# Transformer decoder layer with self-attention, cross-attention and routed experts

A Trainium2 kernel in raw Bass, and a series of changes to it. Each change is traced through the code, then its result is given.

The kernel runs self-attention and then cross-attention over 16 heads in eight groups of two, and continues with a routed expert stage; a layer norm follows each of the three. In attention the PE writes score rows into the `SR` banks, and the DVE reduces them to row maxima in `mx`. `max_turn` transposes those maxima into `M`, `split_max` splits their negatives into three bf16 parts, and the SP queue writes them back as extra rows of `Qs`. The PE then writes score columns into `ST`, the ACT engine exponentiates them into `prob`, `values` accumulates in `O`, and `o_turn` transposes the copy `osb` into `M` for `normalise`. Counting semaphores such as `_row_free`, `_mx`, `_mx_copied`, `_o_copied` and `_normed` order the engines, while the row maxima of later groups overlap the columns of the current one.

## The inputs

The reference program's inputs, by name, type and shape:

~~~text
x: float32 [1, 1024, 128]
ctx_1024: float32 [1, 6404, 128]
mask_SxS2_ik0: int32 [1024, 6404]
L0_attn_Wq: float32 [128, 128]
L0_attn_bq: float32 [128]
L0_attn_Wk: float32 [128, 8]
L0_attn_bk: float32 [8]
L0_attn_Wv: float32 [128, 8]
L0_attn_bv: float32 [8]
L0_attn_Wo: float32 [128, 128]
L0_attn_bo: float32 [128]
L0_xattn_Wq: float32 [128, 128]
L0_xattn_bq: float32 [128]
L0_xattn_Wk: float32 [128, 128]
L0_xattn_bk: float32 [128]
L0_xattn_Wv: float32 [128, 128]
L0_xattn_bv: float32 [128]
L0_xattn_Wo: float32 [128, 128]
L0_xattn_bo: float32 [128]
L0_ffn_router_w: float32 [8, 128]
L0_ffn_router_b: float32 [8]
L0_ffn_expert_w: float32 [8, 128, 128]
L0_ffn_expert_b: float32 [8, 128]
~~~

## The kernel

This version passes the check below. Parts that the changes do not touch are left out, as marked.

~~~python
from contextlib import ExitStack
from functools import partial
import concourse.bass as bass
from concourse import mybir
F32 = mybir.dt.float32
BF16 = mybir.dt.bfloat16
I32 = mybir.dt.int32
U8 = mybir.dt.uint8
ALU = mybir.AluOpType
ACT = mybir.ActivationFunctionType
AX = mybir.AxisListType
ds = bass.ds
P = 128
D = 128
Q = 1024
QT = Q // P
HEADS = 16
DH = D // HEADS
GH = 2
NG = HEADS // GH
KEYS = 6404
PAIR = 256
NP = -(-KEYS // PAIR)
KPAD = NP * PAIR
FRONT = KPAD - KEYS
NB = KPAD // P
SELF_PAIRS = Q // PAIR
MIN_PAIRS = 3
SPLIT = 3
SROWS = SPLIT * SPLIT * DH
PEN = SROWS
MAXROW = SROWS + 1
KR = MAXROW + SPLIT
CH = GH * PAIR // P
NBANK = GH * QT * PAIR // 512
E = 8
EPS = 1e-5
SCALE = float(DH) ** -0.5
PENALTY = -(2.0 ** 100)
VW = DH + 1
def decoder_layer(nc, t, out):
    ctx = ExitStack()
    with ctx:
        def sb(name, shape, dt=F32):
            return ctx.enter_context(nc.sbuf_tensor(name, shape, dt))
        def ps(name, shape):
            return ctx.enter_context(nc.psum_tensor(name, shape, F32))
        def sem(name):
            return ctx.enter_context(nc.semaphore(name))
        def dram(name, shape, dt):
            return nc.dram_tensor(name, shape, dt, kind="Internal").ap()
# ... lines 52 to 67 left out
        Kx = sb("Kx", [P, 3, GH, KPAD], BF16)
        prob = sb("prob", [P, CH, Q])
        Vs = sb("Vs", [P, Q // P, VW])
        Vx = sb("Vx", [P, NB, HEADS, VW])
        vst = sb("vst", [P, 2, GH, VW])
        real = sb("real", [P, NB])
        ctxs = sb("ctxs", [P, PAIR])
        kf = sb("kf", [P, PAIR])
        kr = sb("kr", [P, PAIR])
        vf = sb("vf", [P, 2, D])
        kp = sb("kp", [P, SPLIT, PAIR], BF16)
        gint = sb("gint", [P, QT, PAIR], I32)
        grow = sb("grow", [P, QT, PAIR], BF16)
        gcol = sb("gcol", [P, QT, PAIR], BF16)
        mx = sb("mx", [P, 2, GH * QT])
        mxt = sb("mxt", [P, GH * QT])
        negm = sb("negm", [GH * QT, P])
        negr = sb("negr", [GH * QT, P])
        mxp = sb("mxp", [GH * QT, SPLIT, P], BF16)
        osb = sb("osb", [P, 512])
        rden = sb("rden", [P, 4, 2 * GH])
        attn = sb("attn", [P, QT, D])
# ... lines 90 to 105 left out
        coefT = sb("coefT", [E, P])
        qf, qr = prob[:, 0, :], prob[:, 1, :]
        qp = prob[:, 2:4, :].bitcast(BF16)[:, :, :].rearrange("p a q -> p (a q)")[:, 0:SPLIT * Q] \
            .rearrange("p (a q) -> p a q", a=SPLIT)
        aT = prob[:, 0, :]
        kp8 = [m_[0:DH, h * 4:h * 4 + 4, :].rearrange("p a b -> p (a b)") for m_, h in ((grow, 0), (grow, 1), (gcol, 0))]
        kf8 = gint[0:DH, 0:4, :].rearrange("p a b -> p (a b)").bitcast(F32)
        kr8 = gint[0:DH, 4:8, :].rearrange("p a b -> p (a b)").bitcast(F32)
        maskI = [Kx[:, b, :, :].rearrange("p h k -> p (h k)").bitcast(I32) for b in range(2)]
        dead8 = Kx[:, 2, 0, 0:KPAD // 2].bitcast(U8)
        acc8 = Kx[:, 2, 0, KPAD // 2:KPAD].bitcast(U8)
        acc = Kx[:, 2, 1, :]
        we = Kx[:, 0, :, :].rearrange("p h k -> p (h k)")[:, 0:2 * E * D].bitcast(F32) \
            .rearrange("p (e o) -> p e o", e=E)
        qd = dram("qd", [SPLIT, D, Q], BF16)
        ksd = dram("ksd", [SPLIT * DH, Q], BF16)
        kd = dram("kd", [HEADS, SPLIT * DH, KPAD], BF16)
        tail = dram("tail", [1 + SPLIT, KPAD], BF16)
        ST = [ps(f"ST{n}", [P, Q]) for n in range(2)]
        SR = [ps(f"SR{n}", [P, 512]) for n in range(2)]
        O = ps("O", [P, 512])
        M = ps("M", [P, 512])
        sems = {n_: sem(n_) for n_ in (
            "in_x in_w cst0 cst q_out k_out k_in krow s_k_ready s_k_ev s_k_parts s_v_ready vs_ones vs_made "
            "mask_in0 mask_in1 mask_used mask_added mask_counts counted flags flag_sums steered pen_made "
            "ctx_in x_k_ready x_k_ev x_k_parts kd_out x_v_ready vf_made vx_made kx_in0 kx_in1 kx_in2 "
            "v_staged grow_in grow_ready grow_free gcol_in gcol_ready gcol_free dve_chain "
            "passed bo2 logits shifted router_exp coef coefT coefT_copied y_all y_bias f_res f_var f_std "
            "out_done stored").split()}
        for a_ in "sx":
            for n_ in ("q_ready q_parts q_in row_ready row_free mx mx_turned mx_copied mx_chain mx_parts "
                       "max_in0 max_in1 col_ready exp pv o_copied o_turned rden normed aT aT_copied y res "
                       "var std x xT xT_copied").split():
                sems[f"{a_}_{n_}"] = sem(f"{a_}_{n_}")
        def S(name):
            return sems[name]
        block = ctx.enter_context(nc.Block())
        def kstack(a, g, rows, hh, start, size):
            if a == "s":
                return Kself[0:rows, ds(start, size)]
            return Kx[0:rows, g % 3, hh, ds(start, size)]
        def loop(eng, start, end):
            if isinstance(end, int):
                yield from range(start, end)
            else:
                with eng.Fori(start, end) as i:
                    yield i
        def at(eng, value):
            return value if isinstance(value, int) else eng.snap(value)
        def wait_count(eng, semaphore, value):
            eng.wait_ge(semaphore, value)
            eng.sem_inc(S("passed"), 1)
        def pe_attention(pe, a, n, n1, general):
            rows_r = SROWS if a == "s" else SROWS + 1
            def row_bank(g, U, i, j):
                pe.wait_ge(S(a + "_row_free"), U * NBANK + (j + 1))
                hh = j // (NBANK // GH)
                for r in range(2):
                    qt = 2 * (j % (NBANK // GH)) + r
                    o = SR[j % 2][:, r * PAIR:(r + 1) * PAIR]
                    mm = nc.tensor.matmul(o, Qs[0:rows_r, GH * g + hh, qt * P:(qt + 1) * P],
                                          kstack(a, g, rows_r, hh, i * PAIR, PAIR),
                                          start=True, stop=not general, skip_group_check=True)
                    if general:
                        mm = nc.tensor.matmul(o, penI[:, :], grow[:, qt, :], start=False, stop=True,
                                              skip_group_check=True)
                mm.then_inc(S(a + "_row_ready"), 1)
            def row_begin(U):
                if general:
                    pe.wait_ge(S("grow_ready"), U + 1)
            def row_end():
                if general:
                    pe.drain().then_inc(S("grow_free"), 1)
            def column(g, T, i, c):
                b, hh = c // GH, c % GH
                pe.wait_ge(S(a + "_exp"), T * CH + (c + 1))
                if general and c == 0:
                    pe.wait_ge(S("gcol_ready"), T + 1)
                for half in range(2):
                    mm = nc.tensor.matmul(ST[c % 2][:, half * 512:(half + 1) * 512],
                                          kstack(a, g, KR, hh, i * PAIR + b * P, P),
                                          Qs[0:KR, GH * g + hh, half * 512:(half + 1) * 512],
                                          start=True, stop=not general, skip_group_check=True)
                    if general:
                        for qt in range(4 * half, 4 * half + 4):
                            mm = nc.tensor.matmul(ST[c % 2][:, qt * P:(qt + 1) * P],
                                                  gcol[:, qt, b * P:(b + 1) * P], penI[:, :],
                                                  start=False, stop=(qt % 4 == 3),
                                                  skip_group_check=True)
                mm.then_inc(S(a + "_col_ready"), 1)
                if general and c == CH - 1:
                    pe.drain().then_inc(S("gcol_free"), 1)
            def values(T, i, b, hh, back=0):
                pe.wait_ge(S(a + "_exp"), T * CH + (GH * b + hh + 3 - CH * back))
                if a == "x" and hh == 0:
                    pe.wait_ge(S("v_staged"), T * 2 + (b + 1 - 2 * back))
                for half in range(2):
                    r = 32 * (2 * hh + half)
                    v = Vs[:, 2 * i + b, :] if a == "s" else vst[:, b, hh, :]
                    mm = nc.tensor.matmul(O[r:r + VW, :], v,
                                          prob[:, GH * b + hh, half * 512:(half + 1) * 512],
                                          start=False, stop=False, skip_group_check=True)
                if hh == GH - 1:
                    mm.then_inc(S(a + "_pv"), 1)
            def clear_o(g):
                if g:
                    pe.wait_ge(S(a + "_o_copied"), g)
                nc.tensor.matmul(O[:, :], zrow[:, 0:P], zrow[:, :], start=True, stop=False,
                                 skip_group_check=True)
            def max_turn(g):
                pe.wait_ge(S(a + "_mx"), n1 * (g + 1))
                if g:
                    pe.wait_ge(S(a + "_mx_copied"), g)
                if g >= 2:
                    pe.wait_ge(S(a + "_normed"), g - 1)
                nc.tensor.transpose(M[0:GH * QT, 0:P], mx[:, g % 2, :], ident[:, :]) \
                    .then_inc(S(a + "_mx_turned"), 1)
            def o_turn(g):
                pe.wait_ge(S(a + "_o_copied"), g + 1)
                pe.wait_ge(S(a + "_mx_copied"), min(g + 2, NG))
                if g:
                    pe.wait_ge(S(a + "_normed"), g)
                for t_ in range(4):
                    mm = nc.tensor.transpose(M[:, t_ * P:(t_ + 1) * P], osb[:, t_ * P:(t_ + 1) * P],
                                             ident[:, :])
                mm.then_inc(S(a + "_o_turned"), 1)
            def loaded(g):
                if a == "x":
                    pe.wait_ge(S(f"kx_in{g % 3}"), n * (4 * 16 * (g // 3 + 1)))
            loaded(0)
            row_begin(0)
            for j in range(NBANK):
                row_bank(0, 0, 0, j)
            row_end()
            for i in loop(pe, 1, n):
                row_begin(i)
                for j in range(NBANK):
                    row_bank(0, i, i, j)
                row_end()
            loaded(1)
            row_begin(n)
            for j in range(NBANK):
                row_bank(1, n, 0, j)
                if j == 1:
                    max_turn(0)
            row_end()
            def step(g, T, i, rg, ri, first=False, last=False):
                U = at(pe, T + n + 1) if rg < NG else None
                def rows(j):
                    if rg < NG:
                        row_bank(rg, U, ri, j)
                def before(hh):
                    if not (first and g == 0):
                        values(T, (i - 1) % n if a == "s" else None, 1, hh, back=1)
                if rg < NG:
                    row_begin(U)
                rows(0)
                if first:
                    before(0), rows(1), before(1), rows(2)
                    pe.wait_ge(S(f"{a}_max_in{g % 2}"), 16 * SPLIT * (g // 2 + 1))
                    column(g, T, i, 0), rows(3), column(g, T, i, 1)
                else:
                    column(g, T, i, 0), rows(1), before(0), rows(2)
                    if last and g + 1 < NG:
                        max_turn(g + 1)
                    column(g, T, i, 1), rows(3), before(1)
                rows(4), column(g, T, i, 2)
                if first:
                    clear_o(g)
                rows(5), values(T, i, 0, 0), rows(6)
                if first and g:
                    o_turn(g - 1)
                column(g, T, i, 3), rows(7)
                if rg < NG:
                    row_end()
                values(T, i, 0, 1)
            for g in range(NG):
                T0 = at(pe, n * g)
                step(g, T0, 0, g + 1, 1, first=True)
                for i in loop(pe, 1, n1):
                    step(g, at(pe, T0 + i), i, g + 1, i + 1)
                if g + 2 < NG:
                    loaded(g + 2)
                step(g, at(pe, T0 + n1), n1, g + 2, 0, last=True)
            for hh in range(GH):
                values(at(pe, n * NG), n1 if a == "s" else None, 1, hh, back=1)
            o_turn(NG - 1)
        def act_attention(act, a, n):
            def step(T):
                for c in range(CH):
                    act.wait_ge(S(a + "_col_ready"), T * CH + (c + 1))
                    if c % GH == 0:
                        act.wait_ge(S(a + "_pv"), T * 2 + (c // GH + 1))
                    nc.scalar.activation(prob[:, c, :], ST[c % 2][:, :], ACT.Exp).then_inc(S(a + "_exp"), 1)
            def copy_o(g):
                act.wait_ge(S(a + "_pv"), n * (2 * (g + 1)) + 2)
                if g:
                    act.wait_ge(S(a + "_o_turned"), g)
                nc.scalar.copy(osb[:, :], O[:, :]).then_inc(S(a + "_o_copied"), 1)
            for g in range(NG):
                T0 = at(act, n * g)
                if g:
                    copy_o(g - 1)
                step(T0)
                with act.Fori(1, n) as i:
                    step(at(act, T0 + i))
            copy_o(NG - 1)
        def dve_attention(dve, a, n, n1):
            parts = [0]
            def row_max(g, U, j, first):
                dve.wait_ge(S(a + "_row_ready"), U * NBANK + (j + 1))
                o = mx[:, g % 2, 2 * j:2 * j + 2] if first else mxt[:, 2 * j:2 * j + 2]
                nc.vector.tensor_reduce(o, SR[j % 2][:, :].rearrange("p (r k) -> p r k", r=2), AX.X,
                                        ALU.max).then_inc(S(a + "_row_free"), 1)
            def row_later(g, U, updates):
                for j in range(NBANK):
                    row_max(g, U, j, False)
                dve.wait_ge(S(a + "_row_free"), U * NBANK + (NBANK + 2))
                nc.vector.tensor_tensor(mx[:, g % 2, :], mx[:, g % 2, :], mxt[:, :], ALU.max) \
                    .then_inc(S(a + "_mx"), 1)
                (dve.wait_ge if a == "s" else partial(wait_count, dve))(S(a + "_mx"), updates)
            def split_max(g):
                def chain(ins):
                    parts[0] += 1
                    ins.then_inc(S(a + "_mx_chain"), 1)
                    dve.wait_ge(S(a + "_mx_chain"), parts[0])
                dve.wait_ge(S(a + "_mx_turned"), g + 1)
                if g:
                    dve.wait_ge(S(f"{a}_max_in{(g - 1) % 2}"), 16 * SPLIT * ((g - 1) // 2 + 1))
                nc.vector.tensor_scalar(negm[:, :], M[0:GH * QT, 0:P], -1.0, None, ALU.mult) \
                    .then_inc(S(a + "_mx_copied"), 1)
                dve.wait_ge(S(a + "_mx_copied"), g + 1)
                chain(nc.vector.tensor_copy(mxp[:, 0, :], negm[:, :]))
                chain(nc.vector.tensor_tensor(negr[:, :], negm[:, :], mxp[:, 0, :], ALU.subtract))
                chain(nc.vector.tensor_copy(mxp[:, 1, :], negr[:, :]))
                chain(nc.vector.tensor_tensor(negm[:, :], negr[:, :], mxp[:, 1, :], ALU.subtract))
                nc.vector.tensor_copy(mxp[:, 2, :], negm[:, :]).then_inc(S(a + "_mx_parts"), 1)
                dve.wait_ge(S(a + "_mx_parts"), g + 1)
            def normalise(g):
                dve.wait_ge(S(a + "_o_turned"), g + 1)
                o = M[:, :].rearrange("p (t h f r) -> p t h f r", t=4, h=GH, f=2)
                nc.vector.reciprocal(rden[:, :, :], M[:, :].rearrange("p (t s r) -> p t s r", t=4, s=4)
                                     [:, :, :, DH]).then_inc(S(a + "_rden"), 1)
                dve.wait_ge(S(a + "_rden"), g + 1)
                rd = rden[:, :, :].rearrange("p t (h f) -> p t h f", h=GH)
                for hh in range(GH):
                    for half in range(2):
                        h0 = (GH * g + hh) * DH
                        ins = nc.vector.tensor_tensor(
                            attn[:, 4 * half:4 * half + 4, h0:h0 + DH], o[:, :, hh, half, 0:DH],
                            rd[:, :, hh, half].unsqueeze(2).to_broadcast([P, 4, DH]), ALU.mult)
                ins.then_inc(S(a + "_normed"), 1)
            dve.sem_inc(S(a + "_row_free"), 2)
            for j in range(NBANK):
                row_max(0, 0, j, True)
            for i in loop(dve, 1, n):
                row_later(0, i, i)
            for j in range(NBANK):
                row_max(1, n, j, True)
                if j == 1:
                    split_max(0)
            for g in range(NG):
                T0 = at(dve, n * g)
                done = at(dve, n1 * (g + 1))
                if g + 1 < NG:
                    row_later(g + 1, at(dve, T0 + n + 1), done + 1)
                if g:
                    normalise(g - 1)
                if g + 1 < NG:
                    for i in loop(dve, 1, n1):
                        row_later(g + 1, at(dve, T0 + n + 1 + i), done + 1 + i)
                    U = at(dve, T0 + n + n)
                    for j in range(NBANK):
                        if g + 2 < NG:
                            row_max(g + 2, U, j, True)
                        if j == 2:
                            split_max(g + 1)
            normalise(NG - 1)
        def sp_max_rows(sp, a, g):
            sp.wait_ge(S(a + "_mx_parts"), g + 1)
            for k in range(SPLIT):
                sp.dma_start(Qs[MAXROW + k:MAXROW + k + 1, GH * g:GH * (g + 1), :]
                             .rearrange("o h (t f) -> o (h t) f", f=P),
                             mxp[:, k, :]).then_inc(S(f"{a}_max_in{g % 2}"), 16)
        def split3(e, src, rest, parts, chain):
            chain(e.tensor_copy(parts[0], src))
            chain(e.tensor_tensor(rest, src, parts[0], ALU.subtract))
            chain(e.tensor_copy(parts[1], rest))
            chain(e.tensor_tensor(src, rest, parts[1], ALU.subtract))
            chain(e.tensor_copy(parts[2], src))
        def chainer(eng, name):
            n_ = [0]
            def chain(ins):
                n_[0] += 1
                ins.then_inc(S(name), 1)
                eng.wait_ge(S(name), n_[0])
            return chain
        @block.sync
        def _(sp):
            def load(dst, src, name):
                sp.dma_start(dst, src).then_inc(S(name), 16)
# ... lines 407 to 430 left out
            def stack_q(a):
                base = {"s": 0, "x": 1}[a]
                for k in range(SPLIT):
                    sp.wait_ge(S(a + "_q_parts"), 2 * k + 1)
                    load(qd[k], qp[:, k, :], "q_out")
                sp.wait_ge(S("q_out"), 48 * (base + 1))
                for k in range(SPLIT):
                    for b in range(SPLIT):
                        r = (k * SPLIT + b) * DH
                        load(Qs[r:r + DH, :, :], qd[k].rearrange("(h d) q -> d h q", d=DH), a + "_q_in")
# ... lines 441 to 445 left out
            for k in range(SPLIT):
                load(Kself[k * SPLIT * DH:(k + 1) * SPLIT * DH, :], ksd[:, :], "k_in")
            for g in range(NG):
                sp_max_rows(sp, "s", g)
            sp.wait_ge(S("steered"), 1)
# ... lines 451 to 454 left out
            with sp.Fori(0, n) as i:
                p = sp.snap(nc.s_assert_within(p0 + i, 0, NP - 1))
                wait_count(sp, S("x_v_ready"), i)
                sp.dma_start(ctxs[:, :], t["ctxT"][:, ds(p * PAIR, PAIR)]).then_inc(S("ctx_in"), 16)
                wait_count(sp, S("x_k_parts"), (i + 1) * 5)
                for b in range(SPLIT):
                    sp.dma_start(kd[:, b * DH:(b + 1) * DH, ds(i * PAIR, PAIR)], kp[:, b, :]) \
                        .then_inc(S("kd_out"), 16)
                wait_count(sp, S("kd_out"), (i + 1) * 48)
            stack_q("x")
            sp.wait_ge(S("krow"), 16 * (2 + SPLIT + 1))
            def load_k(g):
                if g >= 3:
                    wait_count(sp, S("x_pv"), n * (2 * (g - 2)) + 2)
                with sp.Fori(0, n) as i:
                    p = sp.snap(nc.s_assert_within(p0 + i, 0, NP - 1))
                    for k in range(SPLIT):
                        sp.dma_start(Kx[k * SPLIT * DH:(k + 1) * SPLIT * DH, g % 3, :, ds(i * PAIR, PAIR)],
                                     kd[GH * g:GH * (g + 1), :, ds(i * PAIR, PAIR)].rearrange("h r k -> r h k")) \
                            .then_inc(S(f"kx_in{g % 3}"), 16)
                    sp.dma_start(Kx[PEN:KR, g % 3, :, ds(i * PAIR, PAIR)],
                                 tail[:, ds(p * PAIR, PAIR)].rearrange("r (o k) -> r o k", o=1)
                                 .to_broadcast([1 + SPLIT, GH, PAIR])) \
                        .then_inc(S(f"kx_in{g % 3}"), 16)
            sp.wait_ge(S("counted"), 1)
            for g in range(3):
                load_k(g)
            for g in range(NG):
                sp_max_rows(sp, "x", g)
                if g >= 1 and g + 2 < NG:
                    load_k(g + 2)
            sp.wait_ge(S("x_normed"), NG)
            load(bo[:, :], t["bo_x"].rearrange("(o f) -> o f", o=1).to_broadcast([P, D]), "bo2")
            load(we, t["we"].rearrange("d (e o) -> d e o", e=E), "bo2")
# ... lines 489 to 493 left out
        def _(pool):
# ... lines 495 to 510 left out
            split3(g_, kf8, kr8, [kp8[b] for b in range(SPLIT)], ch)
            half = KPAD // 4
            def load_mask(q):
                if q >= 2:
                    pool.wait_ge(S("mask_used"), 4 * (q - 1))
                pool.dma_start(maskI[q % 2], t["mask"][q * P:(q + 1) * P, :]).then_inc(S(f"mask_in{q % 2}"), 16)
            load_mask(0)
            load_mask(1)
            for q in range(QT):
                pool.wait_ge(S(f"mask_in{q % 2}"), 16 * (q // 2 + 1))
                dst = acc8 if q == 0 else dead8
                for c in range(4):
                    w = slice(c * half, (c + 1) * half)
                    g_.tensor_scalar(dst[:, w], maskI[q % 2][:, w], 0.0, None, ALU.is_equal) \
                        .then_inc(S("mask_used"), 1)
                pool.wait_ge(S("mask_used"), 4 * (q + 1))
# ... lines 527 to 534 left out
            n = pool.snap(pool.value_load(steer[0:1, 1:2], min_val=MIN_PAIRS, max_val=NP))
            n1 = pool.snap(pool.value_load(steer[0:1, 3:4], min_val=MIN_PAIRS - 1, max_val=NP - 1))
            general = pool.snap(pool.value_load(steer[0:1, 2:3], min_val=0, max_val=1))
            with pool.Fori(0, n) as i:
# ... lines 539 to 542 left out
                def ch(ins):
                    k[0] += 1
                    ins.then_inc(S("x_k_parts"), 1)
                    wait_count(pool, S("x_k_parts"), c5 + k[0])
                split3(g_, kf[:, :], kr[:, :], [kp[:, b, :] for b in range(SPLIT)], ch)
            def stage_v(g, T, i, b):
                wait_count(pool, S("x_pv"), T * 2 + (b + 1))
                g_.tensor_copy(vst[:, b, :, :], Vx[:, ds(i * 2 + b, 1), GH * g:GH * (g + 1), :]
                               .rearrange("p o h d -> p (o h) d")).then_inc(S("v_staged"), 1)
            def gen_fetch(dst, view, U, i):
                wait_count(pool, S(view + "_free"), U + 1)
                pool.dma_start(gint[:, :, :], t["mask"].rearrange("(t p) k -> p t k", p=P)
                               [:, :, ds(i * PAIR, PAIR)]).then_inc(S(view + "_in"), 16)
                wait_count(pool, S(view + "_in"), U * 16 + 16)
                g_.tensor_scalar(dst[:, :, :], gint[:, :, :], 0.0, None, ALU.is_equal) \
                    .then_inc(S(view + "_ready"), 1)
                wait_count(pool, S(view + "_ready"), U + 1)
            def stream(gen):
# ... lines 561 to 566 left out
                def step(g, T, i, gr, ir):
                    if gen:
                        gen_fetch(gcol, "gcol", T, i)
                        if gr < NG:
                            gen_fetch(grow, "grow", pool.snap(T + n + 1), ir)
                    stage_v(g, T, i, 0)
                    stage_v(g, T, i, 1)
                for g in range(NG):
                    T0 = at(pool, n * g)
                    with pool.Fori(0, n1) as i:
# ... lines 577 to 583 left out
        def layer_norm(dve, a, chain):
            for q in range(QT):
                dve.wait_ge(S(a + "_res"), q + 1)
                chain(nc.vector.bn_stats(stat[:, q, :], x[:, q, :]))
                nc.vector.bn_aggr(mv[:, q, :], stat[:, q, :]).then_inc(S(a + "_var"), 1)
            dve.wait_ge(S(a + "_std"), 1)
            chain(nc.vector.reciprocal(rstd[:, :], rstd[:, :]))
        @block.vector
        def _(dve):
# ... lines 593 to 595 left out
            v.memset(Qs[64:96, :, :], 1.0).then_inc(S("cst"), 1)
            v.memset(Vs[:, :, :], 1.0).then_inc(S("vs_ones"), 1)
            def scaled_q(a, bq):
                dve.wait_ge(S(a + "_q_ready"), 1)
                dve.wait_ge(S("in_x" if a == "s" else "in_w"), 16 * (7 if a == "s" else 14))
                ch(v.tensor_scalar(qf, ST[0][:, :], bq[:, 0:1], SCALE, ALU.add, ALU.mult))
                n_ = [0]
                def c2(ins):
                    n_[0] += 1
                    ins.then_inc(S(a + "_q_parts"), 1)
                    dve.wait_ge(S(a + "_q_parts"), n_[0])
                split3(v, qf, qr, [qp[:, b, :] for b in range(SPLIT)], c2)
            dve.wait_ge(S("s_k_ready"), 1)
            v.tensor_scalar(kf8, ST[1][0:DH, :], bk_s[:, 0:1], None, ALU.add).then_inc(S("s_k_ev"), 1)
            scaled_q("s", bq_s)
            dve.wait_ge(S("s_v_ready"), 1)
# ... lines 612 to 662 left out
            with dve.Fori(0, n) as i:
                dve.wait_ge(S("x_k_ready"), i + 1)
                dve.wait_ge(S("x_k_parts"), i * 5)
                v.tensor_scalar(kf[:, :], ST[0][:, 0:PAIR], bk_x[:, 0:1], None, ALU.add).then_inc(S("x_k_ev"), 1)
                dve.wait_ge(S("x_v_ready"), i + 1)
                for b in range(2):
# ... lines 669 to 673 left out
                    v.tensor_scalar(dst[:, :, 0:DH], vf[:, b, :].rearrange("p (h d) -> p h d", d=DH),
                                    real[:, ds(blk, 1)], None, ALU.mult).then_inc(S("vx_made"), 1)
                    v.tensor_copy(dst[:, :, DH:DH + 1], real[:, ds(blk, 1)].unsqueeze(1)
                                  .to_broadcast([P, HEADS, 1])).then_inc(S("vx_made"), 1)
# ... lines 678 to 683 left out
            L = M[:, 0:QT * E].rearrange("p (t e) -> p t e", e=E)
            def bc(a):
                return a.unsqueeze(2).to_broadcast([P, QT, E])
# ... lines 687 to 718 left out
            def std(a):
                act.wait_ge(S(a + "_var"), QT)
                act.wait_ge(S("cst"), 8)
                nc.scalar.activation(rstd[:, :], mv[:, :, 1], ACT.Sqrt, bias=eps[:, 0:1]).then_inc(S(a + "_std"), 1)
# ... lines 723 to 736 left out
        def _(pe):
            mmul = nc.tensor.matmul
            pe.wait_ge(S("in_x"), 16 * 7)
            for h in range(2):
                mm = mmul(ST[1][0:DH, h * 512:(h + 1) * 512], wk_s[:, :], xT[:, h * 512:(h + 1) * 512],
                          start=True, stop=True)
            mm.then_inc(S("s_k_ready"), 1)
            def project_q(a, w):
                for h in range(2):
                    mm = mmul(ST[0][:, h * 512:(h + 1) * 512], w[:, :], xT[:, h * 512:(h + 1) * 512],
                              start=True, stop=True)
                mm.then_inc(S(a + "_q_ready"), 1)
            project_q("s", wq_s)
            for b in range(Q // P):
                mm = mmul(M[:, b * DH:(b + 1) * DH], xT[:, b * P:(b + 1) * P], wv_s[:, :], start=True, stop=True)
            mm.then_inc(S("s_v_ready"), 1)
            pe.wait_ge(S("cst"), 8)
            pe.wait_ge(S("in_w"), 16 * 14)
# ... lines 755 to 761 left out
            pe_attention(pe, "s", SELF_PAIRS, SELF_PAIRS - 1, False)
            pe.wait_ge(S("s_normed"), NG)
            pe.wait_ge(S("mask_counts"), 1)
            for j in range(NB):
                mm = mmul(M[:, j:j + 1], acc[:, j * P:(j + 1) * P], ones[:, 0:1], start=True, stop=True)
            mm.then_inc(S("counted"), 1)
            pe.wait_ge(S("flags"), 1)
            mmul(M[:, 64:64 + 2 * NB], ones[:, :], lp[:, :], start=True, stop=True)
            nc.tensor.transpose(M[0:NB, 192:192 + P], cnt[:, :], ident[:, :]).then_inc(S("flag_sums"), 1)
            pe.wait_ge(S("steered"), 1)
            n = pe.snap(pe.value_load(steer[0:1, 1:2], min_val=MIN_PAIRS, max_val=NP))
            n1 = pe.snap(pe.value_load(steer[0:1, 3:4], min_val=MIN_PAIRS - 1, max_val=NP - 1))
            general = pe.snap(pe.value_load(steer[0:1, 2:3], min_val=0, max_val=1))
            with pe.Fori(0, n) as i:
                pe.wait_ge(S("ctx_in"), i * 16 + 16)
                pe.wait_ge(S("vx_made"), i * 4)
                mmul(ST[0][:, 0:PAIR], wk_x[:, :], ctxs[:, :], start=True, stop=True).then_inc(S("x_k_ready"), 1)
                for b in range(2):
                    mm = mmul(ST[1][:, b * D:(b + 1) * D], ctxs[:, b * P:(b + 1) * P], wv_x[:, :],
                              start=True, stop=True)
                mm.then_inc(S("x_v_ready"), 1)
            def project_out(a, w):
                pe.wait_ge(S(a + "_normed"), NG)
                if a == "s":
                    pe.wait_ge(S("vx_made"), n * 4)
                for q in range(QT):
                    mm = nc.tensor.transpose(ST[0][:, q * P:(q + 1) * P], attn[:, q, :], ident[:, :])
                mm.then_inc(S(a + "_aT"), 1)
                pe.wait_ge(S(a + "_aT_copied"), 1)
                for q in range(QT):
                    mm = mmul(ST[1][:, q * D:(q + 1) * D], aT[:, q * P:(q + 1) * P], w[:, :], start=True, stop=True)
                    if q % 4 == 3:
                        mm.then_inc(S(a + "_y"), 1)
                pe.wait_ge(S(a + "_x"), QT)
                for q in range(QT):
                    mm = nc.tensor.transpose(ST[0][:, q * P:(q + 1) * P], x[:, q, :], ident[:, :])
                mm.then_inc(S(a + "_xT"), 1)
                pe.wait_ge(S(a + "_xT_copied"), 1)
            project_out("s", wo_s)
# ... lines 801 to 809 left out
            for q in range(QT):
                mm = mmul(M[:, q * E:(q + 1) * E], xT[:, q * P:(q + 1) * P], wr[:, :], start=True, stop=True)
            mm.then_inc(S("logits"), 1)
            pe.wait_ge(S("bo2"), 32)
            for q in range(QT):
                if q >= 2:
                    pe.wait_ge(S("f_res"), q - 1)
                for h in range(2):
                    mm = mmul(ST[q % 2][:, h * 512:(h + 1) * 512], xT[:, q * P:(q + 1) * P],
                              we[:, 4 * h:4 * h + 4, :].rearrange("p e o -> p (e o)"), start=True, stop=True)
                mm.then_inc(S("y_all"), 1)
                pe.wait_ge(S("coef"), 1)
                if q:
                    pe.wait_ge(S("f_res"), q)
                nc.tensor.transpose(M[0:E, 128:128 + P], lg[:, 5, q, :], ident[:, :]).then_inc(S("coefT"), 1)
                pe.wait_ge(S("coefT_copied"), q + 1)
                mmul(M[:, 256:256 + D], coefT[:, :], be[:, :], start=True, stop=True).then_inc(S("y_bias"), 1)
def kernel(**inputs):
    import numpy as np
# ... lines 829 to 846 left out
    for name, v in laid.items():
        v = np.ascontiguousarray(v)
        arrays["in_" + name] = v
        t[name] = nc.dram_tensor("in_" + name, v.shape, mybir.dt.from_np(v.dtype), kind="ExternalInput").ap()
    out = nc.dram_tensor("out_0", (Q, D), F32, kind="ExternalOutput").ap()
# ... lines 852 to 855 left out
~~~

## The check

Each version is built for the chip and then run in the instruction-level simulator with its race detector on. The run must end, and the outputs must be finite and agree with the reference within bounds. A version can fail by a data race (a PSUM bank conflict among them), a semaphore race, a deadlock, NaN or inf, wrong values, a read of memory that it has not written, or a refusal by the build. The simulator fills memory that was never written with NaN and refuses most reads of bytes that still belong to an earlier tile.

## Change 1, to the kernel above

~~~diff
--- before.py
+++ after.py
@@ -223,8 +223,6 @@
             def o_turn(g):
                 pe.wait_ge(S(a + "_o_copied"), g + 1)
                 pe.wait_ge(S(a + "_mx_copied"), min(g + 2, NG))
-                if g:
-                    pe.wait_ge(S(a + "_normed"), g)
                 for t_ in range(4):
                     mm = nc.tensor.transpose(M[:, t_ * P:(t_ + 1) * P], osb[:, t_ * P:(t_ + 1) * P],
                                              ident[:, :])
~~~

The change removes from `o_turn` the PE wait on `_normed`, leaving the waits on `_o_copied` and `_mx_copied` before the four transposes into `M`. Two things are to be checked: whether the `_mx_copied` wait places the reads of `M` by `normalise(g - 1)` before `o_turn(g)` in the groups before the last, and whether the reads of `M` by `normalise(NG - 2)` are ordered before `o_turn(NG - 1)`.

`o_turn(g)` waits for `_mx_copied` at `min(g + 2, NG)`. For g up to 6, count g + 2 is raised by `split_max(g + 1)`, which the DVE reaches in loop pass g, after `normalise(g - 1)`. It reads what `max_turn(g + 1)` wrote, and from g = 1 on the PE issues that transpose only with `_normed` at g. `o_turn(g)` stands later in the PE's stream, so the groups before the last are ordered.

For g = 7 the `min` gives 8. `split_max(7)` raises that count in DVE pass 6, while `normalise(6)` stands in pass 7. `max_turn(7)` waited for `_normed` at 6, which covers `normalise(5)`. `_o_copied` at 8 comes from `copy_o(7)`, whose waits are `_pv` and `_o_turned` at 7; `o_turn(6)` raises the latter before `normalise(6)` starts.

Group 7 issues no row bank. In self-attention its PE waits before `o_turn(7)` are on `_exp`, `_o_copied`, `_max_in1` and, in `o_turn(6)`, `_mx_copied` at 8, and none follows `normalise(6)`. The transposes of `o_turn(7)` write `M` with nothing ordering them after the reads by `normalise(6)`. The Trainium skill's PSUM page names such an overlap a bank collision.

Verdict: it fails with a data race.

Result: the version failed with a data race.

~~~text
PsumBankConflict: PSUM bank conflict (core 0): PE WRITE(M) and the earlier DVE READ(M) both use PSUM bank 7, partitions 0-31, and nothing orders them: the earlier instruction is DVE instruction #374 and engine PE is only synchronized with DVE instructions through #369. Two engines may not access one 2048-byte PSUM bank within the same 32-partition quadrant at the same time, reads included and whether or not their bytes overlap (here partitions 0-127 on DVE and 0-127 on PE): the bank is one single-ported RAM per partition and the hardware does not arbitrate. On trn2 the NEFF runs to completion and NRT reports TRAINIUM_NC_ERROR_TYPE_PSUM_COLLISION (NRT_EXEC_COMPLETED_WITH_ERR, code 1004), a colliding read can return corrupted data and a colliding Activation or DVE write is mostly dropped; measured for every pairing of a PE write, an Activation read or write and a DVE read or write in one block, clean across quadrants and across banks. Order the two with a semaphore wait, or put them on different banks. (neuron-cc's scheduler fences such pairs, in a pass concourse does not run; Tile serializes the accesses to each PSUM bank.)
[cut]
~~~

## Change 2, to the kernel above

~~~diff
--- before.py
+++ after.py
@@ -214,8 +214,6 @@
                                  skip_group_check=True)
             def max_turn(g):
                 pe.wait_ge(S(a + "_mx"), n1 * (g + 1))
-                if g:
-                    pe.wait_ge(S(a + "_mx_copied"), g)
                 if g >= 2:
                     pe.wait_ge(S(a + "_normed"), g - 1)
                 nc.tensor.transpose(M[0:GH * QT, 0:P], mx[:, g % 2, :], ident[:, :]) \
~~~

The change removes from `max_turn` the PE wait on `_mx_copied`, leaving the waits on `_mx` and, from the third group on, `_normed`. Two things are to be checked: whether the `_mx` count awaited by `max_turn(g)` is reached only after `split_max(g - 1)` has read `M`, and whether every read of `M` by an earlier `normalise` is complete before that transpose.

`max_turn(g)` waits for `_mx` at `n1 * (g + 1)`. Each group contributes `n1` increments, one per `row_later`, which is 3 in self-attention. When the DVE enters `split_max(g - 1)`, groups 0 to g - 1 have given `n1 * g`. The increments of group g come from `row_later(g, ...)`, which stands after `split_max(g - 1)` in the DVE's stream. Inside `split_max` the DVE reads `M` with one `tensor_scalar` and then stops at `dve.wait_ge(S(a + "_mx_copied"), g + 1)`. Every increment above `n1 * g` therefore comes after that read has completed, and the awaited count lies `n1` above it.

`o_turn(g - 2)` fills `M` in the first step of group g - 1, and `max_turn(g)` runs in the last step of that group. The latest earlier reader is thus `normalise(g - 2)`, and the wait for `_normed` at g - 1 counts exactly through it. The increment sits on the last of its four multiplies; the DVE waits for the reciprocal itself, and the Trainium skill's PSUM page gives VectorE a strict FIFO queue. For g = 0 and 1 no `o_turn` of this attention has yet run.

Verdict: it passes the check.

Result: the version passed the check.

## Change 3, to the kernel above

~~~diff
--- before.py
+++ after.py
@@ -245,9 +245,10 @@
             loaded(1)
             row_begin(n)
             for j in range(NBANK):
+                if j == 2:
+                    max_turn(0)
+                    pe.wait_ge(S(a + "_mx_copied"), 1)
                 row_bank(1, n, 0, j)
-                if j == 1:
-                    max_turn(0)
             row_end()
             def step(g, T, i, rg, ri, first=False, last=False):
                 U = at(pe, T + n + 1) if rg < NG else None
~~~

The change places `max_turn(0)` just ahead of `row_bank(1, n, 0, 2)` and adds a PE wait there for `_mx_copied` to reach 1. Two things are to be checked: whether the DVE reaches the `_mx_copied` increment in `split_max(0)` using only row banks the PE has already issued, and whether `mx[:, 0, :]` is complete when `max_turn(0)` reads it.

In self-attention n is 4, and `row_bank(1, 4, 0, 1)` waits for `_row_free` at 34: the 2 initial increments plus the 32 reductions of group 0, whose banks are all issued. The DVE then runs `row_max(1, 4, 0, True)` and `row_max(1, 4, 1, True)`, which wait for `_row_ready` at 33 and 34, both issued before the new wait. At `if j == 1` it enters `split_max(0)`, which needs `_mx_turned` at 1 from the `max_turn(0)` just issued; `if g:` skips the DMA wait. Its first `tensor_scalar` raises `_mx_copied` to 1. Row bank j = 2 is needed only after that, so the PE's wait ends. Cross-attention has the same order with its own n.

`row_max(0, 0, j, True)` writes two columns of `mx[:, 0, :]` for each of eight j, all 16. Each `row_later` waits until its eight reductions have raised `_row_free`, takes the maximum in place and raises `_mx`. `max_turn(0)` waits for `n1`, so all three updates in self-attention are in. The first-pair reductions of group 1 write `mx[:, 1, :]`, the other slot, and its later ones write `mxt`.

Verdict: it passes the check.

Result: the version passed the check.

## Change 4, on top of change 3

This one passes the check and is taken as given; later changes start from it.

~~~diff
--- before.py
+++ after.py
@@ -122,9 +122,12 @@
         kd = dram("kd", [HEADS, SPLIT * DH, KPAD], BF16)
         tail = dram("tail", [1 + SPLIT, KPAD], BF16)
         ST = [ps(f"ST{n}", [P, Q]) for n in range(2)]
+        SR_BANK = (0, 1, 2, 0, 1, 2, 0, 1)
+        SR_BACK = (2, 2, 4, 3, 3, 3, 3, 3)
         SR = [ps(f"SR{n}", [P, 512]) for n in range(2)]
         O = ps("O", [P, 512])
         M = ps("M", [P, 512])
+        SR.append(M)
         sems = {n_: sem(n_) for n_ in (
             "in_x in_w cst0 cst q_out k_out k_in krow s_k_ready s_k_ev s_k_parts s_v_ready vs_ones vs_made "
             "mask_in0 mask_in1 mask_used mask_added mask_counts counted flags flag_sums steered pen_made "
@@ -158,11 +161,11 @@
         def pe_attention(pe, a, n, n1, general):
             rows_r = SROWS if a == "s" else SROWS + 1
             def row_bank(g, U, i, j):
-                pe.wait_ge(S(a + "_row_free"), U * NBANK + (j + 1))
+                pe.wait_ge(S(a + "_row_free"), U * NBANK + (j + 3 - SR_BACK[j]))
                 hh = j // (NBANK // GH)
                 for r in range(2):
                     qt = 2 * (j % (NBANK // GH)) + r
-                    o = SR[j % 2][:, r * PAIR:(r + 1) * PAIR]
+                    o = SR[SR_BANK[j]][:, r * PAIR:(r + 1) * PAIR]
                     mm = nc.tensor.matmul(o, Qs[0:rows_r, GH * g + hh, qt * P:(qt + 1) * P],
                                           kstack(a, g, rows_r, hh, i * PAIR, PAIR),
                                           start=True, stop=not general, skip_group_check=True)
@@ -195,18 +198,18 @@
                 mm.then_inc(S(a + "_col_ready"), 1)
                 if general and c == CH - 1:
                     pe.drain().then_inc(S("gcol_free"), 1)
-            def values(T, i, b, hh, back=0):
-                pe.wait_ge(S(a + "_exp"), T * CH + (GH * b + hh + 3 - CH * back))
-                if a == "x" and hh == 0:
+            def values(T, i, b, back=0):
+                pe.wait_ge(S(a + "_exp"), T * CH + (GH * b + GH + 2 - CH * back))
+                if a == "x":
                     pe.wait_ge(S("v_staged"), T * 2 + (b + 1 - 2 * back))
-                for half in range(2):
-                    r = 32 * (2 * hh + half)
-                    v = Vs[:, 2 * i + b, :] if a == "s" else vst[:, b, hh, :]
-                    mm = nc.tensor.matmul(O[r:r + VW, :], v,
-                                          prob[:, GH * b + hh, half * 512:(half + 1) * 512],
-                                          start=False, stop=False, skip_group_check=True)
-                if hh == GH - 1:
-                    mm.then_inc(S(a + "_pv"), 1)
+                for hh in range(GH):
+                    for half in range(2):
+                        r = 32 * (2 * hh + half)
+                        v = Vs[:, 2 * i + b, :] if a == "s" else vst[:, b, hh, :]
+                        mm = nc.tensor.matmul(O[r:r + VW, :], v,
+                                              prob[:, GH * b + hh, half * 512:(half + 1) * 512],
+                                              start=False, stop=False, skip_group_check=True)
+                mm.then_inc(S(a + "_pv"), 1)
             def clear_o(g):
                 if g:
                     pe.wait_ge(S(a + "_o_copied"), g)
@@ -255,31 +258,36 @@
                 def rows(j):
                     if rg < NG:
                         row_bank(rg, U, ri, j)
-                def before(hh):
+                def before():
                     if not (first and g == 0):
-                        values(T, (i - 1) % n if a == "s" else None, 1, hh, back=1)
+                        values(T, (i - 1) % n if a == "s" else None, 1, back=1)
                 if rg < NG:
                     row_begin(U)
                 rows(0)
                 if first:
-                    before(0), rows(1), before(1), rows(2)
+                    rows(1), before(), rows(2)
                     pe.wait_ge(S(f"{a}_max_in{g % 2}"), 16 * SPLIT * (g // 2 + 1))
                     column(g, T, i, 0), rows(3), column(g, T, i, 1)
                 else:
-                    column(g, T, i, 0), rows(1), before(0), rows(2)
+                    column(g, T, i, 0), rows(1)
                     if last and g + 1 < NG:
                         max_turn(g + 1)
-                    column(g, T, i, 1), rows(3), before(1)
-                rows(4), column(g, T, i, 2)
+                    before()
+                    if last and g + 1 < NG:
+                        pe.wait_ge(S(a + "_mx_copied"), g + 2)
+                    elif g:
+                        pe.wait_ge(S(a + "_normed"), g)
+                    rows(2), column(g, T, i, 1), rows(3)
+                rows(4), column(g, T, i, 2), rows(5)
                 if first:
                     clear_o(g)
-                rows(5), values(T, i, 0, 0), rows(6)
-                if first and g:
-                    o_turn(g - 1)
-                column(g, T, i, 3), rows(7)
+                values(T, i, 0), rows(6), column(g, T, i, 3), rows(7)
                 if rg < NG:
                     row_end()
-                values(T, i, 0, 1)
+                if first and g:
+                    if rg < NG:
+                        pe.wait_ge(S(a + "_row_free"), U * NBANK + NBANK)
+                    o_turn(g - 1)
             for g in range(NG):
                 T0 = at(pe, n * g)
                 step(g, T0, 0, g + 1, 1, first=True)
@@ -288,8 +296,7 @@
                 if g + 2 < NG:
                     loaded(g + 2)
                 step(g, at(pe, T0 + n1), n1, g + 2, 0, last=True)
-            for hh in range(GH):
-                values(at(pe, n * NG), n1 if a == "s" else None, 1, hh, back=1)
+            values(at(pe, n * NG), n1 if a == "s" else None, 1, back=1)
             o_turn(NG - 1)
         def act_attention(act, a, n):
             def step(T):
@@ -316,7 +323,7 @@
             def row_max(g, U, j, first):
                 dve.wait_ge(S(a + "_row_ready"), U * NBANK + (j + 1))
                 o = mx[:, g % 2, 2 * j:2 * j + 2] if first else mxt[:, 2 * j:2 * j + 2]
-                nc.vector.tensor_reduce(o, SR[j % 2][:, :].rearrange("p (r k) -> p r k", r=2), AX.X,
+                nc.vector.tensor_reduce(o, SR[SR_BANK[j]][:, :].rearrange("p (r k) -> p r k", r=2), AX.X,
                                         ALU.max).then_inc(S(a + "_row_free"), 1)
             def row_later(g, U, updates):
                 for j in range(NBANK):
@@ -379,7 +386,7 @@
                     for j in range(NBANK):
                         if g + 2 < NG:
                             row_max(g + 2, U, j, True)
-                        if j == 2:
+                        if j == 1:
                             split_max(g + 1)
             normalise(NG - 1)
         def sp_max_rows(sp, a, g):
~~~

## Change 5, on top of change 4

~~~diff
--- before.py
+++ after.py
@@ -217,8 +217,6 @@
                                  skip_group_check=True)
             def max_turn(g):
                 pe.wait_ge(S(a + "_mx"), n1 * (g + 1))
-                if g:
-                    pe.wait_ge(S(a + "_mx_copied"), g)
                 if g >= 2:
                     pe.wait_ge(S(a + "_normed"), g - 1)
                 nc.tensor.transpose(M[0:GH * QT, 0:P], mx[:, g % 2, :], ident[:, :]) \
@@ -226,8 +224,6 @@
             def o_turn(g):
                 pe.wait_ge(S(a + "_o_copied"), g + 1)
                 pe.wait_ge(S(a + "_mx_copied"), min(g + 2, NG))
-                if g:
-                    pe.wait_ge(S(a + "_normed"), g)
                 for t_ in range(4):
                     mm = nc.tensor.transpose(M[:, t_ * P:(t_ + 1) * P], osb[:, t_ * P:(t_ + 1) * P],
                                              ident[:, :])
~~~

The change removes the PE wait on `_mx_copied` from `max_turn` and the PE wait on `_normed` from `o_turn`. Two things are to be checked: whether `split_max(g - 1)` has read `M` before `max_turn(g)` writes it, and whether the waits left in `step` order the reads of `M` by `normalise(g - 1)` before `o_turn(g)` for every group, the last included.

`split_max(g - 1)` raises `_mx_copied` to g with the instruction that reads `M`. In the version it starts from, the PE waits for that count outside `max_turn`. For g = 1 it is `pe.wait_ge(S(a + "_mx_copied"), 1)` after `max_turn(0)`. For g from 2 on it is the last step of group g - 2, which waits for (g - 2) + 2 = g before `rows(2)`. `max_turn(g)` stands in the last step of group g - 1, later in the same PE stream, so the read is complete before it writes.

`normalise(g - 1)` raises `_normed` to g with its last multiply. Every middle step of group g meets `elif g:` and waits for `_normed` at g. `loop(pe, 1, n1)` makes two such steps in self-attention, where `n1` is 3, and at least one in cross-attention, where `min_val=MIN_PAIRS - 1` is 2. `o_turn(g)` follows them, in the first step of group g + 1. For g = 7, `g + 1 < NG` is false, so the last step also takes `elif g:` and waits for 7 before the closing `o_turn(NG - 1)`. For g = 0 no `normalise` precedes.

Verdict: it passes the check.

Result: the version passed the check.
